# A change to a kernel

A Trainium2 kernel in raw Bass. Each change is traced through the code before it is run; then its result is given, and at the end why.

## The inputs

From the reference program:

~~~python
kernel_name = 'mk_perceiver_d1_seqx_r4_6d8b02'
~~~

The reference program's inputs, by name, type and shape:

~~~text
x: float32 [4, 256, 256]
ctx_768: float32 [4, 4096, 192]
L0_xattn_Wq: float32 [256, 256]
L0_xattn_bq: float32 [256]
L0_xattn_Wk: float32 [192, 256]
L0_xattn_bk: float32 [256]
L0_xattn_Wv: float32 [192, 256]
L0_xattn_bv: float32 [256]
L0_xattn_Wo: float32 [256, 256]
L0_xattn_bo: float32 [256]
L0_attn_Wk: float32 [256, 256]
L0_attn_Wq: float32 [256, 256]
L0_attn_Wv: float32 [256, 256]
L0_attn_Wo: float32 [256, 256]
L0_attn_bo: float32 [256]
L0_attn_kln_g: float32 [16]
L0_attn_kln_b: float32 [16]
L0_attn_qln_g: float32 [16]
L0_attn_qln_b: float32 [16]
L0_ffn_slot_init: float32 [64, 256]
L0_ffn_w1: float32 [512, 128]
L0_ffn_b1: float32 [128]
L0_ffn_w2: float32 [128, 64]
L0_ffn_b2: float32 [64]
L0_ffn_tau: float32 [1]
L0_ffn_Wih: float32 [768, 256]
L0_ffn_Whh: float32 [768, 256]
L0_ffn_bih: float32 [768]
L0_ffn_bhh: float32 [768]
L0_ffn_wq: float32 [256, 64]
L0_ffn_bq: float32 [64]
L0_ffn_wk: float32 [256, 64]
L0_ffn_bk: float32 [64]
L0_ffn_wv: float32 [256, 256]
L0_ffn_bv: float32 [256]
L0_ffn_ln_g: float32 [256]
L0_ffn_ln_b: float32 [256]
L0_ffn_wvp: float32 [256, 256]
L0_ffn_bvp: float32 [256]
L0_ffn_wo: float32 [256, 256]
L0_ffn_bo: float32 [256]
~~~

## The kernel

This version passes the check below. Parts that the changes do not touch are left out, as marked.

~~~python
from contextlib import ExitStack
import concourse.bass as bass
from concourse import mybir
ALU = mybir.AluOpType
ACT = mybir.ActivationFunctionType
F32 = mybir.dt.float32
BF16 = mybir.dt.bfloat16
I32 = mybir.dt.int32
AX = mybir.AxisListType
P = 128
B, T, D = 4, 256, 256
S, C = 4096, 192
H = 16
DH = D // H
VW = DH + 1
NT = B * T // P
QT = T // P
# ... lines 18 to 21 left out
NQ = B * H // 4
UQ = 64
# ... lines 24 to 28 left out
NX = 16
CLIP = 10000.0
EPS = 1e-5
SL = 64
FH = 128
QS = D // 4
NEAR = 9800.0
def build(nc, a, out):
    with ExitStack() as ctx:
        def sb(name, shape, dt=F32):
            return ctx.enter_context(nc.sbuf_tensor(name, shape, dt))
        banks = ctx.enter_context(ExitStack())
        def psum(name, n=1):
            shape = [P, 512] if n == 1 else [P, n, 512]
            return banks.enter_context(nc.psum_tensor(name, shape, F32))
        def sem(name):
            return ctx.enter_context(nc.semaphore(name))
        st = [psum(f"st{n}") for n in range(3)]
        mxb = [psum(f"mx{n}") for n in range(2)]
        acc = psum("acc")
        misc = psum("misc")
        kps = psum("kps")
        banks.close()
        setA, setB = psum("setA", 4), psum("setB", 4)
        x_sb = sb("x_sb", [P, NT, D])
        xn = sb("xn", [P, NT, D])
        xnT = sb("xnT", [P, 2, B * T])
        o_sb = sb("o_sb", [P, B, QT, D])
        v_raw = sb("v_raw", [P, 64 * H * VW])
        v4 = v_raw[:, :].rearrange("p (t h d) -> p t h d", t=64, d=VW)
        kst = sb("kst", [P, 4, RB * 512], BF16)
        qst = sb("qst", [P, 12, T], BF16)
        prob = sb("prob", [P, 8, 512])
# ... lines 62 to 68 stand in the diff
        wv = sb("wv", [P, 2, D])
        wq = sb("wq", [P, 2, D])
        bq = sb("bq", [P, 2])
# ... lines 72 to 75 left out
        kspare = (o_sb[:, 1:4, :, :].rearrange("p b q d -> p (b q d)").bitcast(BF16)
# ... lines 77 to 91 left out
        accs = sb("accs", [P, T])
# ... lines 93 to 101 left out
        stats = sb("stats", [P, NT, 6])
        mv = sb("mv", [P, NT, 2])
        rstd = sb("rstd", [P, NT, 2])
        ident = sb("ident", [P, P])
# ... lines 106 to 108 left out
        epsc = sb("epsc", [P, 1])
        onescol = sb("onescol", [P, 1])
        cflat = ctx4[:, :, :, :].rearrange("p a n t -> p (a n t)")
        ones = cflat[0:1, 0:512]
# ... lines 113 to 117 left out
        slotT = wqflat[:, 0:256].rearrange("p (c s) -> p c s", c=2)
# ... lines 119 to 124 left out
        b2t = sb("b2t", [P, SL])
        pre = sb("pre", [P, 1])
        top8 = sb("top8", [P, NT, 8])
# ... lines 128 to 135 stand in the diff
        wt = {}
        at = 0
        for name, c, n in (("L0_xattn_Wo", 2, D), ("attn_WkqT", 2, 2 * D), ("attn_WvT", 2, D), ("attn_WoT", 2, D),
                           ("L0_ffn_w1", 4, FH), ("L0_ffn_w2", 1, SL), ("ffn_WihT", 2, 3 * D),
                           ("ffn_WhhT", 2, 3 * D), ("L0_ffn_wq", 2, QS), ("L0_ffn_wk", 2, QS),
                           ("L0_ffn_wv", 2, D), ("L0_ffn_wvp", 2, D), ("L0_ffn_wo", 2, D)):
            wt[name] = late[:, at:at + c * n].rearrange("p (c n) -> p c n", c=c)
# ... lines 143 to 146 left out
        v2o = o_sb[:, :, :, :].rearrange("p b q d -> p (b q) d")
# ... lines 148 to 159 left out
        hsum = free_k[:, 9472:9728].rearrange("p (t h) -> p t h", t=NT)
        hvar = free_k[:, 9728:9984].rearrange("p (t h) -> p t h", t=NT)
        hsd = free_k[:, 9984:10240].rearrange("p (t h) -> p t h", t=NT)
# ... lines 163 to 168 stand in the diff
        halfones = sb("halfones", [P, 2, 2 * DH])
        hT = kqc.rearrange("p t h d -> p (t h d)")[:, 0:1024]
# ... lines 171 to 200 left out
        kscr = nc.dram_tensor("kscr", [D, 3, B * S], BF16, kind="Internal").ap()
# ... lines 202 to 210 left out
        x_in, x_rest, w_in, wv_in, wq_in, bo_in, x_bias = (
            sem(n) for n in ("x_in", "x_rest_in", "w_in", "wv_in", "wq_in", "bo_in", "x_bias"))
        consts, rest_set, bqs_set = sem("consts"), sem("rest_set"), sem("bqs_set")
        ln_st, ln_ag, ln_sq, ln_rc, ln_xn = (sem(f"ln_{n}") for n in ("stats", "aggr", "sqrt", "recip", "out"))
        xnT_ps, xnT_act, xnT_dve = sem("xnT_ps"), sem("xnT_act"), sem("xnT_dve")
# ... lines 216 to 229 left out
        pv_done, acc_out, fin_ps, fin_rcp, head_out = (
            sem(n) for n in ("pv_done", "acc_out", "fin_ps", "fin_rcp", "head_out"))
        stored = sem("stored")
        rows_in, late_in, small_in = sem("rows_in"), sem("late_in"), sem("small_in")
        gb_ps, gb_out = sem("gb_ps"), sem("gb_out")
        out_ps, x_new = sem("out_ps"), sem("x_new")
# ... lines 236 to 239 left out
        v2_zero, a_ps, a_max, a_part, sel_set, shT_ps, shT_out, a_exp, p_used, o2_rc, o2_out = (
            sem(f"a_{n}") for n in ("zero", "ps", "max", "part", "sel", "shT_ps", "shT_out", "exp", "p_used",
                                    "o_recip", "o_out"))
        sm_out, cv_out, tau_out, g_pre_ps, g_pre_out = (
# ... lines 244 to 288 left out
        def _(sp):
# ... lines 290 to 319 left out
            def load_block(n):
# ... lines 321 to 324 left out
                src = kscr[r0:r0 + 64, :, b * S + k * 512:b * S + (k + 1) * 512]
# ... lines 326 to 333 left out
            def load_q(q):
                b, r0, to = q // 4, 64 * (q % 4), 4 * (q % 3)
# ... lines 336 to 381 left out
            for q in range(NQ):
                for k in range(8):
# ... lines 384 to 398 left out
                    if q == 1 and k == 1:
# ... lines 400 to 404 left out
                        sp.dma_start(tau[:, 0:1], a["L0_ffn_tau"].rearrange("(o n) -> o n", o=1)
                                     .to_broadcast([P, 1])).then_inc(small_in, 16)
                        sp.dma_start(b2t[:, :], a["L0_ffn_b2"].rearrange("(o n) -> o n", o=1)
                                     .to_broadcast([P, SL])).then_inc(small_in, 16)
                        with nc.allow_non_contiguous_dma("short vectors onto partitions"):
                            for n, name in enumerate(("L0_attn_kln_g", "L0_attn_kln_b", "L0_attn_qln_g",
# ... lines 411 to 413 left out
                            for n, name in enumerate(("L0_ffn_ln_g", "L0_ffn_ln_b", "L0_ffn_bvp")):
                                sp.dma_start(colv[:, n, :],
                                             a[name].rearrange("(c p) -> p c", p=P)).then_inc(small_in, 16)
                    if q == 12 and k == 2:
                        for c in (NCH - 2, NCH - 1):
                            sp.wait_ge(*written(c))
# ... lines 420 to 425 stand in the diff
            for n in range(4):
                sp.wait_ge(x_new, 8 + n + 1)
                sp.dma_start(out[n].rearrange("(q p) d -> p q d", p=P), x_sb[:, 2 * n:2 * n + 2, :]).then_inc(stored, 16)
            sp.wait_ge(stored, 16 * 4)
        @block.gpsimd
        def _(pool):
            pool.memset(ident[:, :], 0.0).then_inc(consts, 1)
            pool.memset(epsc[:, :], EPS).then_inc(consts, 1)
            pool.wait_ge(consts, 2)
            pool.affine_select(out=ident[:, :], in_=ident[:, :], compare_op=ALU.not_equal, fill=1.0, base=0,
# ... lines 436 to 463 left out
            def add_bias(k):
                pool.wait_ge(ln_xn, NT * (k + 1))
                for n in range(4):
                    xs = x_sb[:, 2 * n:2 * n + 2, :]
# ... lines 468 to 543 left out
            pool.wait_ge(pv_done, 16 * NQ)
            pool.memset(low_vh[:, 0:2048], 0.0).then_inc(sel_set, 1)
            pool.memset(v2e, 0.0).then_inc(v2_zero, 1)
            pool.wait_ge(xnT_ps, 8)
# ... lines 548 to 552 left out
            pool.tensor_tensor(lexp, lexp, lsum[:, :, 1:2].to_broadcast([P, NT, SL]), ALU.mult).then_inc(l_sum, 1)
        @block.scalar
        def _(act):
            act.dma_start(x_sb[:, 0:2, :], a["x"][0].rearrange("(q p) d -> p q d", p=P)).then_inc(x_in, 16)
# ... lines 557 to 559 left out
            act.dma_start(wv[:, 0, :], a["L0_xattn_Wv"][0:P, :]).then_inc(wv_in, 16)
            act.dma_start(wv[0:C2, 1, :], a["L0_xattn_Wv"][P:C, :]).then_inc(wv_in, 16)
            act.dma_start(wv[C2:C2 + 1, 1, :], a["L0_xattn_bv"].rearrange("(o n) -> o n", o=1)).then_inc(wv_in, 16)
# ... lines 563 to 577 stand in the diff
                               ACT.Copy).then_inc(xnT_act, 1)
            def queries(b):
                act.wait_ge(bqs_set, 1)
                act.wait_ge(q_ps, b + 1)
                for g in range(2):
                    act.activation(q_sb[:, g, b * T:(b + 1) * T], misc[:, g * T:(g + 1) * T], ACT.Identity,
                                   bias=bqs[:, g:g + 1], scale=DH ** -0.5).then_inc(q_full, 1)
            def k_first(c):
# ... lines 586 to 588 left out
                act.activation(parts_of(c)[:, :, 0, :], bank_of_k(c)[:, :].rearrange("p (g t) -> p g t", g=2),
                               ACT.Copy).then_inc(k_1, 1)
            def v_copy(bank, c):
# ... lines 592 to 594 left out
                if c >= 32:
                    act.wait_ge(pv_done, 16 * (4 * (c // 16 - 1) - 1) + c % 16 + 1)
# ... lines 597 to 608 left out
            def save_acc(q):
                act.wait_ge(pv_done, 16 * (q + 1))
                wait(act, fin_ps, q)
                act.activation(accs[:, :], acc[:, 0:T], ACT.Copy).then_inc(acc_out, 1)
# ... lines 613 to 619 left out
            def load_first(n):
                act.wait_ge(*written(2 * n))
                act.wait_ge(*written(2 * n + 1))
                src = kscr[0:64, :, n * 512:(n + 1) * 512]
# ... lines 624 to 668 left out
            act.activation(pre[:, :], epsc[:, :], ACT.Exp)
# ... lines 670 to 676 left out
            act.wait_ge(consts, 7)
            for n in range(NU):
# ... lines 679 to 685 stand in the diff
                if t == 4 and q > 0:
                    save_acc(q - 1)
                if t == 6:
                    low_bound(q, 1)
                if t % 8 == 5:
# ... lines 691 to 694 left out
                    if c is not None:
                        v_copy(kps, c)
                if t == 60 and q + 1 < NQ:
# ... lines 698 to 708 stand in the diff
                act.wait_ge(kq_ps, t + 1)
                if t >= 4:
# ... lines 711 to 713 left out
            def values_out(n):
                act.wait_ge(v2_ps, n + 1)
                act.wait_ge(v2_zero, 2)
                for e, v2 in enumerate((v2e, v2o)):
                    act.activation(
                        v2[:, 2 * n:2 * n + 2, :].rearrange("p t (h e d) -> p t h e d", e=2, d=DH)[:, :, :, e, :],
                        four[n][:, :].rearrange("p (t h e d) -> p t h e d", t=2, e=2, d=DH)[:, :, :, e, :],
                        ACT.Copy).then_inc(v2_out, 1)
            def head_sd(n):
                half = slice(4 * n, 4 * n + 4)
                act.wait_ge(kq_var, half.stop)
                act.activation(hsd[:, half, :], hvar[:, half, :], ACT.Sqrt, bias=epsc[:, :],
                               scale=1.0 / DH).then_inc(kq_sd, 1)
# ... lines 727 to 735 left out
            act.wait_ge(gb_out, 1)
            for m in range(4):
                act.wait_ge(kqT_ps, 2 * m + 2)
                for e in range(2):
                    act.activation((qeT, qoT)[e][:, :, m * T:(m + 1) * T],
                                   (acc, kps, st[1], mxb[0])[m][:, :].rearrange("p (g t) -> p g t", g=2), ACT.Identity,
                                   bias=gbp[:, 1 + e, 1:2], scale=gbp[:, 1 + e, 0:1]).then_inc(qT_out, 1)
            act.wait_ge(sel_set, 14)
            def shift_turned(b):
                at = (setB[:, 0:2, 3 * P:4 * P], setA[:, 2:4, 3 * P:4 * P])[b // 3]
                act.wait_ge(a_max, 8 * b + 14) if b < 3 else act.wait_ge(shT_ps, 1)
                act.activation(shT[:, b * T:(b + 1) * T].rearrange("p (n q) -> p n q", n=2), at,
                               ACT.Copy).then_inc(shT_out, 1)
            for b in range(3):
                shift_turned(b)
            for n in range(16):
                act.wait_ge(a_ps, 16 + n + 1)
                if n >= 2:
                    act.wait_ge(p_used, n - 1)
# ... lines 755 to 762 stand in the diff
                act.wait_ge(h_ps, n + 1)
                act.activation(hT[:, n * 512:(n + 1) * 512], (mxb[1], acc)[n][:, :], ACT.Gelu,
                               bias=cvec[:, :]).then_inc(h_out, 1)
# ... lines 766 to 769 left out
            for r in range(2):
                act.wait_ge(g_ps, r + 1)
                act.activation(rz[:, r, :], (mxb[0], misc)[r][:, :], ACT.Sigmoid).then_inc(g_rz, 1)
# ... lines 773 to 776 left out
            for n in range(2):
                act.wait_ge(alT_ps, n + 1)
                act.activation(alphaT[:, n, :], (acc, st[0])[n][:, 0:T], ACT.Copy).then_inc(alT_out, 1)
            act.wait_ge(v4_ps, 1)
            act.activation(vs4.rearrange("p r d -> p (r d)"), mxb[1][:, :], ACT.Copy).then_inc(v4_out, 1)
# ... lines 782 to 789 left out
        def _(dve):
# ... lines 791 to 797 left out
            def k_rest(c):
                dve.wait_ge(k_1, c + 1)
                wait(dve, k_3, c - 1)
                dve.tensor_tensor(kres[:, c % 2, :, :], bank_of_k(c)[:, :].rearrange("p (g t) -> p g t", g=2),
                                  parts_of(c)[:, :, 0, :], ALU.subtract).then_inc(k_r, 1)
            def norm_part(first, end):
                for j in range(first, end):
                    dve.bn_stats(stats[:, j, :], x_sb[:, j, :]).then_inc(ln_st, 1)
                for j in range(first, end):
                    dve.wait_ge(ln_st, j + 1)
                    dve.bn_aggr(mv[:, j, :], stats[:, j, :]).then_inc(ln_ag, 1)
            def norm_scale(first, end, n):
                dve.wait_ge(ln_sq, n)
                dve.reciprocal(rstd[:, first:end, 1], rstd[:, first:end, 0]).then_inc(ln_rc, 1)
                dve.wait_ge(ln_rc, n)
# ... lines 813 to 822 stand in the diff
                                st[2][:, :].rearrange("p (c t) -> p c t", c=2)).then_inc(xnT_dve, 1)
            def reduce_unit(n):
                q, m = n // UQ, n % UQ
# ... lines 826 to 830 left out
            def shift_step(q, t):
                if t == 52:
                    dve.wait_ge(max_red, UQ * (q + 1))
                    dve.reduce_max(rowmax[:, :, :], mxp[:, q % 2, :, :, :], AX.X).then_inc(m_row, 1)
                elif t == 53:
# ... lines 836 to 883 left out
            def normalise(q):
# ... lines 885 to 888 left out
                to = o_sb[:, q // 4, :, 64 * (q % 4):64 * (q % 4) + 64].rearrange("p n (j d) -> p n j d", j=4)
# ... lines 890 to 911 left out
            dve.wait_ge(ln_sq, 2)
            dve.reciprocal(rstd[:, 2:NT, 1], rstd[:, 2:NT, 0]).then_inc(ln_rc, 1)
            for m in range(AHEAD):
# ... lines 915 to 918 left out
                if m % 2 == 0 and 4 <= m < 16:
                    j = m // 2
                    dve.wait_ge(ln_rc, 2)
                    dve.tensor_scalar(xn[:, j, :], x_sb[:, j, :], mv[:, j, 0:1], rstd[:, j, 1:2],
                                      ALU.subtract, ALU.mult).then_inc(ln_xn, 1)
                for b in (1, 3):
                    if m == after_fill(26 + 4 * b):
                        turned_early(b)
                for c in range(16, KLEAD):
# ... lines 928 to 933 stand in the diff
                    reduce_unit(n + AHEAD)
                if t == 0:
                    dve.wait_ge(flag_abs, q + 1)
                    wait(dve, clip_done, UQ * q)
# ... lines 938 to 946 left out
                if q + 1 < NQ:
                    shift_step(q + 1, t)
                elif t == 2:
# ... lines 950 to 993 stand in the diff
                dve.reduce_sum(hvar[:, t, :], sq[:, t % 4, :, :], AX.X).then_inc(kq_var, 1)
            def kq_recip(half):
                dve.wait_ge(kq_sd, half + 1)
                dve.reciprocal(hrs[:, 4 * half:4 * half + 4, :], hsd[:, 4 * half:4 * half + 4, :]).then_inc(kq_rs, 1)
            def kq_scale(t):
                dve.wait_ge(kq_rs, t // 4 + 1)
                dve.tensor_tensor(kqc[:, t, :, :], ring[t % 4][:, :].rearrange("p (h d) -> p h d", d=DH),
                                  hrs[:, t, :].unsqueeze(2).to_broadcast([P, 2 * H, DH]), ALU.mult).then_inc(kq_n, 1)
            def keys_out(m):
                dve.wait_ge(kqT_ps, 2 * m + 1)
                dve.tensor_scalar(kT[:, :, m * T:(m + 1) * T],
                                  (mxb[1], misc, st[0], st[2])[m][:, :].rearrange("p (g t) -> p g t", g=2),
                                  gbp[:, 0, 0:1], gbp[:, 0, 1:2], ALU.mult, ALU.add).then_inc(kT_out, 1)
# ... lines 1007 to 1019 left out
            def a_maxima(n):
                b, r = n // 4, n % 4
                bank = (setB, setA)[n % 2]
# ... lines 1023 to 1041 left out
            def a_norm(u):
                bank, inv = setA[:, u % 2, :], arcp[u % 2]
# ... lines 1044 to 1046 left out
                dve.reciprocal(inv[:, :], bank[:, T:2 * T]).then_inc(o2_rc, 1)
                dve.wait_ge(o2_rc, u + 1)
                dve.tensor_tensor(xnT[:, u % 2, (u // 2) * T:(u // 2 + 1) * T], bank[:, 0:T], inv[:, :],
                                  ALU.mult).then_inc(o2_out, 1)
# ... lines 1051 to 1055 left out
            add = add_norm(1, (st[2], mxb[0], st[2], mxb[0]))
            for u in range(8):
                a_norm(u)
                if u in (2, 4, 6):
                    add(u // 2 - 1)
# ... lines 1061 to 1067 stand in the diff
                                     b2t[:, :].unsqueeze(1).to_broadcast([P, NT, SL]), ALU.mult,
                                     ALU.add).then_inc(lg_out, 1)
            dve.wait_ge(lg_out, 1)
# ... lines 1071 to 1073 left out
            dve.tensor_tensor(e8, top8[:, :, :], top8[:, :, 0:1].to_broadcast([P, NT, 8]), ALU.subtract).then_inc(l_sub, 1)
            dve.tensor_tensor(lsub, lg, top8[:, :, 0:1].to_broadcast([P, NT, SL]), ALU.subtract).then_inc(l_sub, 1)
            for t in range(NT):
                if t == 4:
# ... lines 1078 to 1080 left out
                    dve.reciprocal(lsum[:, :, 1], lsum[:, :, 0]).then_inc(l_sum, 1)
# ... lines 1082 to 1134 left out
            dve.wait_ge(ln_sq, 7)
            dve.reciprocal(rstd[:, 0:2, 1], rstd[:, 0:2, 0]).then_inc(ln_rc, 1)
            dve.wait_ge(ln_rc, 7)
            for r in range(2):
                dve.tensor_scalar(y[:, r, :], y[:, r, :], mv[:, r, 0:1], rstd[:, r, 1:2],
                                  ALU.subtract, ALU.mult).then_inc(ln_xn, 1)
            dve.wait_ge(yT_ps, 1)
            for c in range(2):
                dve.tensor_scalar(yT[:, c, :], st[0][:, c * T:(c + 1) * T], colv[:, 0, c:c + 1], colv[:, 1, c:c + 1],
                                  ALU.mult, ALU.add).then_inc(yT_out, 1)
            dve.wait_ge(sv_ps, 1)
            for m in range(2):
                dve.tensor_scalar(svT[:, m, :], st[1][:, m * T:(m + 1) * T], colv[:, 2, m:m + 1], None,
                                  ALU.add).then_inc(sv_out, 1)
            for n in range(4):
                dve.wait_ge(out_ps, 8 + n + 1)
                dve.wait_ge(x_bias, 8 + n + 1)
                xs = x_sb[:, 2 * n:2 * n + 2, :].rearrange("p t d -> p (t d)")
# ... lines 1153 to 1168 stand in the diff
                pe.wait_ge(ln_xn, 2 * (b + 1))
                if b > 0:
                    pe.wait_ge(xnT_act, 1 + (b - 1) // 2)
                    wait(pe, xnT_dve, b // 2)
                for c in range(2):
                    for j in range(2):
                        tr = pe.matmul(st[2][:, (2 * c + j) * P:(2 * c + j + 1) * P], normed(2 * b + j, c), ident[:, :],
                                       start=True, stop=True)
                tr.then_inc(xnT_ps, 1)
            def queries(b):
                pe.wait_ge(xnT_act, 1 + b // 2)
                wait(pe, xnT_dve, (b + 1) // 2)
# ... lines 1181 to 1247 left out
            def spread_low(q, pair):
# ... lines 1249 to 1254 left out
                pe.matmul(misc[:, :], shrow[0:99, :], qst[0:99, at:at + 2, :].rearrange("p j t -> p (j t)"),
                          start=True, stop=True).then_inc(low_ps, 1)
            def values(q, k):
                pe.wait_ge(exp_done, UQ * q + 4 * k + 4)
                pe.wait_ge(clip_done, UQ * q + 4 * k + 4)
# ... lines 1260 to 1262 left out
                if k == 0:
                    wait(pe, acc_out, q)
                    if q == 0:
                        pe.wait_ge(k_r, KLEAD)
                for n in range(2 * k, 2 * k + 2):
# ... lines 1268 to 1274 stand in the diff
                pe.wait_ge(acc_out, q + 1)
                wait(pe, head_out, 2 * q)
                pe.wait_ge(low_set, min(2 * q + 4, 2 * NQ))
                for qt in range(QT):
                    mm = pe.matmul(misc[:, qt * P:(qt + 1) * P], accs[:, qt * P:(qt + 1) * P], ident[:, :],
                                   start=True, stop=True)
# ... lines 1281 to 1288 stand in the diff
                    pe.wait_ge(small_in, 16 * 13)
                    pe.wait_ge(sm_out, 2)
                    pe.wait_ge(max_red, NU)
                    for c in range(2):
                        pe.matmul(mxb[0][:, 8:9], wt["L0_ffn_w1"][:, 2 + c, :], smean[:, 1, c:c + 1], start=(c == 0),
                                  stop=False)
                    pe.matmul(mxb[0][:, 8:9], bias["L0_ffn_b1"], ones[0:1, 0:1], start=False, stop=True)
                    for n in range(3):
# ... lines 1297 to 1313 stand in the diff
                early_k(0, g)
            pe.wait_ge(consts, 3)
# ... lines 1316 to 1356 left out
            for n in range(NU):
# ... lines 1358 to 1370 left out
                if t % 8 in (0, 4):
# ... lines 1372 to 1380 left out
                    if c is not None:
# ... lines 1382 to 1385 left out
                        project_v(kps, ctx4[:, 2 + c % 2, :, :], g)
                if t == 59 and q + 1 < NQ:
                    turn_shift(q + 1, 0)
                if t == 61 and q + 1 < NQ:
                    turn_shift(q + 1, 1)
                if q == NQ - 1:
                    slot_products(t)
            values(NQ - 1, 15)
            finish(NQ - 1)
            def keep_busy(n, bank):
# ... lines 1396 to 1418 stand in the diff
                if t >= 4:
                    pe.wait_ge(kq_n, t - 3)
                for c in range(2):
                    mm = pe.matmul(ring[t % 4][:, :], xnT[:, c, t * P:(t + 1) * P], wt["attn_WkqT"][:, c, :],
                                   start=(c == 0), stop=(c == 1))
                mm.then_inc(kq_ps, 1)
            def own_values(t):
                for c in range(2):
                    mm = pe.matmul(four[t // 2][:, (t % 2) * D:(t % 2 + 1) * D], xnT[:, c, t * P:(t + 1) * P],
# ... lines 1428 to 1437 stand in the diff
                heads(t)
            for t in range(6, NT):
                own_values(t)
            for m in range(4):
                pe.wait_ge(v2_out, 4 if m == 0 else 8)
                for which in range(2):
                    bank = (four[2 * m + which] if m < 2 else ring[2 * (m - 2) + which])
                    for g in range(2):
                        for j in range(2):
                            t = 2 * m + j
                            pe.wait_ge(kq_n, t + 1)
                            tr = pe.transpose(bank[:, (g * 2 + j) * P:(g * 2 + j + 1) * P],
                                              kqc[:, t, which * H + 8 * g:which * H + 8 * g + 8, :], ident[:, :])
                    tr.then_inc(kqT_ps, 1)
            def a_scores(n):
                b, r = n // 4, n % 4
                g, e = r // 2, r % 2
                bank = (setB, setA)[n % 2]
# ... lines 1456 to 1473 left out
            def a_turn(b, bank):
                pe.wait_ge(a_part, 4 * b + 4)
                for qt in range(QT):
                    tr = pe.matmul(bank[:, qt, 3 * P:4 * P], aparts[:, 2 * b + qt, :], identb[:, :],
# ... lines 1478 to 1533 left out
            def own_out(b):
                pe.wait_ge(o2_out, 2 * b + 2)
                if b >= 2:
                    pe.wait_ge(x_new, 4 + b - 1)
                for j in range(2):
                    t = 2 * b + j
                    for c in range(2):
                        mm = pe.matmul((st[2], mxb[0])[b % 2][:, j * D:(j + 1) * D], xnT[:, c, t * P:(t + 1) * P],
                                       wt["attn_WoT"][:, c, :], start=(c == 0), stop=(c == 1))
                mm.then_inc(out_ps, 1)
# ... lines 1544 to 1547 left out
                if n in (5, 9, 13):
                    own_out(n // 4 - 1)
            pe.wait_ge(a_exp, 16)
# ... lines 1551 to 1560 stand in the diff
                mm.then_inc(h_ps, 1)
            for t in range(NT):
                pe.wait_ge(h_out, t // 4 + 1)
                to = misc[:, t * SL:(t + 1) * SL]
                mm = pe.matmul(to, hT[:, t * P:(t + 1) * P], wt["L0_ffn_w2"][:, 0, :], start=True, stop=True)
            mm.then_inc(lg_ps, 1)
            wih = wt["ffn_WihT"]
            gates = ((mxb[0], kps), (misc, mxb[1]))
# ... lines 1569 to 1588 left out
            for c in range(2):
                for r in range(2):
                    tr = pe.transpose(st[2][:, (c * 2 + r) * P:(c * 2 + r + 1) * P], si[:, r, c * P:(c + 1) * P],
# ... lines 1592 to 1610 left out
            for c in range(2):
                for r in range(2):
# ... lines 1613 to 1615 left out
                    tr = pe.transpose(st[1][:, (c * 2 + r) * P:(c * 2 + r + 1) * P], snew[:, r, c * P:(c + 1) * P],
# ... lines 1617 to 1643 left out
            for r in range(2):
                tr = pe.matmul(misc[:, r * P:(r + 1) * P], att[:, r, :], ident[:, :], start=True, stop=True)
# ... lines 1646 to 1655 left out
            for c in range(2):
                for r in range(2):
                    tr = pe.transpose(st[0][:, (c * 2 + r) * P:(c * 2 + r + 1) * P], y[:, r, c * P:(c + 1) * P],
# ... lines 1659 to 1674 left out
            for r in range(2):
                pe.wait_ge(svo_out, r + 1)
                for j in range(2):
                    for e in range(2):
                        half = slice(e * SL, (e + 1) * SL)
# ... lines 1680 to 1704 left out
~~~

## The check

Each version is built for the chip and then run in the instruction-level simulator with its race detector on. The run must end, and the outputs must be finite and agree with the reference within bounds. A version can fail by a data race, a semaphore race, a deadlock, NaN or inf, wrong values, a read of memory that it has not written, or a refusal by the build. The simulator fills memory that was never written with NaN and refuses most reads of bytes that still belong to an earlier tile.

## Change 1, to the kernel above

~~~diff
--- before.py
+++ after.py
@@ -62,7 +62,7 @@
         xn_p = xn[:, :, :].rearrange("p t d -> p (t d)").rearrange("p (n q) -> p n q", q=512)
         xnT_p = xnT[:, :, :].rearrange("p c t -> p (c t)").rearrange("p (n q) -> p n q", q=512)
         def exps(u):
-            n = u % NX
+            n = u % (NX if u < UQ * (NQ - 1) else 8)
             return prob[:, n, :] if n < 8 else xn_p[:, n - 8, :] if n < 12 else xnT_p[:, n - 12, :]
         ctx4 = sb("ctx4", [P, 4, 2, CH])
         wk = sb("wk", [P, 2, D])
@@ -128,8 +128,7 @@
         top8_flat = top8[:, :, :].rearrange("p t n -> p (t n)")
         bias = {}
         at = 0
-        for name, n in (("L0_ffn_bih", 3 * D), ("L0_ffn_bhh", 3 * D),
-                        ("L0_ffn_b1", FH), ("L0_ffn_bq", QS), ("L0_ffn_bk", QS), ("L0_ffn_bv", D)):
+        for name, n in (("L0_ffn_b1", FH), ("L0_ffn_bq", QS), ("L0_ffn_bk", QS), ("L0_ffn_bv", D)):
             bias[name] = brow[0:1, at:at + n]
             at += n
         late = v_raw[:, 0:8192]
@@ -163,6 +162,7 @@
         hrs = free_k[:, 10240:10496].rearrange("p (t h) -> p t h", t=NT)
         amax = free_k[:, 10496:10624].rearrange("p (t j r) -> p t j r", t=NT, j=4)
         ares = free_k[:, 10624:10752].rearrange("p (t j r) -> p t j r", t=NT, j=4)
+        gate_bias = xn[:, 0:6, :].rearrange("p t d -> p (t d)").rearrange("p (n w) -> p n w", n=2)
         gpre = (wk[:, :, :].rearrange("p c n -> p (c n)"), wv[:, :, :].rearrange("p c n -> p (c n)"))
         hmean = top8_flat
         arcp = (low[:, 0, :], accs[:, :])
@@ -420,6 +420,11 @@
                         for name, row in bias.items():
                             sp.dma_start(row, a[name].rearrange("(o n) -> o n", o=1)).then_inc(rows_in, 16)
                         sp.wait_ge(pv_done, 16 * 12)
+                    if q == NQ - 1 and k == 0:
+                        sp.wait_ge(pv_done, 16 * (NQ - 1))
+                        for n, name in enumerate(("L0_ffn_bih", "L0_ffn_bhh")):
+                            sp.dma_start(gate_bias[:, n, :], a[name].rearrange("(o n) -> o n", o=1)
+                                         .to_broadcast([P, 3 * D])).then_inc(rows_in, 16)
                     if 3 <= 8 * (q - 12) + k < 3 + len(wt):
                         name = list(wt)[8 * (q - 12) + k - 3]
                         sp.dma_start(wt[name], a[name].rearrange("(c p) n -> p c n", p=P)).then_inc(late_in, 16)
@@ -563,15 +568,6 @@
             def deviation(first, end):
                 act.wait_ge(ln_ag, end)
                 act.activation(rstd[:, first:end, 0], mv[:, first:end, 1], ACT.Sqrt, bias=epsc[:, :]).then_inc(ln_sq, 1)
-            def norm_sd(k):
-                split = 4 if k == 1 else 6
-                for half in (slice(0, split), slice(split, NT)):
-                    act.wait_ge(ln_ag, NT * k + half.stop)
-                    act.activation(rstd[:, half, 0], mv[:, half, 1], ACT.Sqrt, bias=epsc[:, :]).then_inc(ln_sq, 1)
-            def turned(k):
-                for n in range(2):
-                    act.wait_ge(xnT_ps, 4 * k + 2 * n + 1)
-                    act.activation(xnT[:, 0, n * 512:(n + 1) * 512], (st[0], st[2])[n][:, :], ACT.Copy).then_inc(xnT_act, 1)
             def turned_early(b):
                 act.wait_ge(xnT_ps, b + 1)
                 act.activation(xnT[:, :, b * T:(b + 1) * T], st[2][:, :].rearrange("p (c t) -> p c t", c=2),
@@ -679,7 +675,7 @@
                 q, t = n // UQ, n % UQ
                 act.wait_ge(st_ps, n + 1)
                 if n >= NX and n % 4 == 0:
-                    act.wait_ge(pv_done, n // 4 - 3)
+                    act.wait_ge(pv_done, n // 4 - (3 if n < UQ * (NQ - 1) + 8 else 1))
                 act.activation(exps(n), st[n % 3][:, :], ACT.Exp).then_inc(exp_done, 1)
                 if t == 2:
                     low_bound(q, 0)
@@ -698,11 +694,16 @@
                     shift_rows(q + 1, 0)
                 if t == 62 and q + 1 < NQ:
                     shift_rows(q + 1, 1)
-            save_acc(NQ - 1)
-            act.wait_ge(head_out, 2 * NQ)
-            turned(1)
-            norm_sd(1)
-            turned(2)
+            def root(k, half):
+                act.wait_ge(ln_ag, NT * k + half.stop)
+                act.activation(rstd[:, half, 0], mv[:, half, 1], ACT.Sqrt, bias=epsc[:, :]).then_inc(ln_sq, 1)
+            def turned_half(k, n):
+                act.wait_ge(xnT_ps, 4 * k + 2 * n + 1)
+                act.activation(xnT[:, 0, n * 512:(n + 1) * 512], (st[0], st[2])[n][:, :], ACT.Copy).then_inc(xnT_act, 1)
+            root(1, slice(0, 6))
+            turned_half(2, 0)
+            root(1, slice(6, NT))
+            turned_half(2, 1)
             ring = (st[0], st[1], st[2], mxb[0])
             four = (mxb[1], acc, misc, kps)
             def square(t):
@@ -755,8 +756,10 @@
                 act.activation(pexp[:, n % 2, :, :], setB[:, :, 0:3 * P], ACT.Exp).then_inc(a_exp, 1)
                 if n == 0:
                     shift_turned(3)
-            norm_sd(2)
-            turned(3)
+            root(2, slice(0, 6))
+            root(2, slice(6, NT))
+            for n in range(2):
+                turned_half(3, n)
             act.activation(pre[:, :], epsc[:, :], ACT.Gelu)
             act.wait_ge(cv_out, 1)
             for n in range(2):
@@ -813,10 +816,9 @@
                 for j in range(first, end):
                     dve.tensor_scalar(xn[:, j, :], x_sb[:, j, :], mv[:, j, 0:1], rstd[:, j, 1:2],
                                       ALU.subtract, ALU.mult).then_inc(ln_xn, 1)
-            def turned(k):
-                for n in range(2):
-                    dve.wait_ge(xnT_ps, 4 * k + 2 * n + 2)
-                    dve.tensor_copy(xnT[:, 1, n * 512:(n + 1) * 512], (st[1], mxb[0])[n][:, :]).then_inc(xnT_dve, 1)
+            def turned_half(k, n):
+                dve.wait_ge(xnT_ps, 4 * k + 2 * n + 2)
+                dve.tensor_copy(xnT[:, 1, n * 512:(n + 1) * 512], (st[1], mxb[0])[n][:, :]).then_inc(xnT_dve, 1)
             def turned_early(b):
                 dve.wait_ge(xnT_ps, b + 1)
                 dve.tensor_copy(xnT[:, :, b * T:(b + 1) * T],
@@ -928,6 +930,30 @@
                     if m == after_fill(55 + 2 * (c - 16)):
                         k_rest(c)
                 shift_step(0, m - LD)
+            def add_norm(k, banks):
+                def add(n):
+                    dve.wait_ge(out_ps, 4 * k + n + 1)
+                    dve.wait_ge(x_bias, 4 * k + n + 1)
+                    xs = x_sb[:, 2 * n:2 * n + 2, :].rearrange("p t d -> p (t d)")
+                    dve.tensor_tensor(xs, xs, banks[n][:, :], ALU.add).then_inc(x_new, 1)
+                    dve.wait_ge(x_new, 4 * k + n + 1)
+                    for j in range(2 * n, 2 * n + 2):
+                        dve.bn_stats(stats[:, j, :], x_sb[:, j, :]).then_inc(ln_st, 1)
+                    for j in range(2 * n, 2 * n + 2):
+                        dve.wait_ge(ln_st, NT * (k + 1) + j + 1)
+                        dve.bn_aggr(mv[:, j, :], stats[:, j, :]).then_inc(ln_ag, 1)
+                return add
+            add = add_norm(0, (mxb[0], mxb[1], kps, acc))
+            def turned_out(n):
+                if n == 0:
+                    dve.wait_ge(pv_done, 16 * (NQ - 1))
+                dve.wait_ge(xnT_ps, 4 + n + 1)
+                dve.tensor_copy(xnT[:, :, n * T:(n + 1) * T], (mxb[0], mxb[1], kps, mxb[1])[n][:, :].rearrange(
+                    "p (c t) -> p c t", c=2)).then_inc(xnT_dve, 1)
+            def scale(first, end):
+                for j in range(first, end):
+                    dve.tensor_scalar(xn[:, j, :], x_sb[:, j, :], mv[:, j, 0:1], rstd[:, j, 1:2],
+                                      ALU.subtract, ALU.mult).then_inc(ln_xn, 1)
             for n in range(NU):
                 q, t = n // UQ, n % UQ
                 if n + AHEAD < NU:
@@ -950,44 +976,44 @@
                     slot_constants()
                 elif t == 4:
                     centre_weights()
-                elif t == 14:
+                elif t == 8:
                     dve.wait_ge(gb_ps, 1)
                     dve.tensor_scalar(gbp[:, :, :].rearrange("p n k -> p (n k)"), mxb[0][:, 0:6], D ** -0.25, None,
                                       ALU.mult).then_inc(gb_out, 1)
                     dve.tensor_copy(cvec[:, :], mxb[0][:, 8:9]).then_inc(cv_out, 1)
-                elif t == 40:
+                elif t == 16:
+                    dve.wait_ge(rows_in, 16 * (len(bias) + 2))
                     dve.wait_ge(g_pre_ps, 1)
-                    for n in range(2):
-                        dve.tensor_copy(gpre[n], (mxb[1], kps)[n][:, :]).then_inc(g_pre_out, 1)
+                    dve.tensor_tensor(gpre[0], mxb[1][:, :], gate_bias[:, 0, 0:2 * D], ALU.add).then_inc(g_pre_out, 1)
+                    dve.wait_ge(g_pre_out, 1)
+                    dve.tensor_tensor(gpre[0], gpre[0], gate_bias[:, 1, 0:2 * D], ALU.add).then_inc(g_pre_out, 1)
+                elif t == 18:
+                    turned_out(0)
+                elif t == 20:
+                    dve.wait_ge(g_pre_ps, 2)
+                    dve.tensor_copy(gpre[1][:, 0:D], gate_bias[:, 0, 2 * D:3 * D]).then_inc(g_pre_out, 1)
+                    dve.tensor_tensor(gpre[1][:, D:2 * D], kps[:, D:2 * D], gate_bias[:, 1, 2 * D:3 * D],
+                                      ALU.add).then_inc(g_pre_out, 1)
+                elif t in (24, 28):
+                    turned_out(t // 4 - 5)
+                elif t in (36, 44, 52):
+                    add((t - 36) // 8)
+            dve.wait_ge(pv_done, 16 * NQ)
+            dve.wait_ge(fin_ps, NQ - 1)
+            dve.tensor_copy(accs[:, :], acc[:, 0:T]).then_inc(acc_out, 1)
+            dve.wait_ge(ln_sq, 3)
+            dve.reciprocal(rstd[:, 0:6, 1], rstd[:, 0:6, 0]).then_inc(ln_rc, 1)
+            dve.wait_ge(ln_rc, 3)
+            scale(0, 2)
             take_sums(NQ - 1)
             normalise(NQ - 1)
-            def add_out(k, banks):
-                for n in range(4):
-                    dve.wait_ge(out_ps, 4 * k + n + 1)
-                    dve.wait_ge(x_bias, 4 * k + n + 1)
-                    xs = x_sb[:, 2 * n:2 * n + 2, :].rearrange("p t d -> p (t d)")
-                    dve.tensor_tensor(xs, xs, banks[n][:, :], ALU.add).then_inc(x_new, 1)
-            four = (mxb[1], acc, misc, kps)
-            def add_norm(k, banks):
-                def add(n):
-                    dve.wait_ge(out_ps, 4 * k + n + 1)
-                    dve.wait_ge(x_bias, 4 * k + n + 1)
-                    xs = x_sb[:, 2 * n:2 * n + 2, :].rearrange("p t d -> p (t d)")
-                    dve.tensor_tensor(xs, xs, banks[n][:, :], ALU.add).then_inc(x_new, 1)
-                    dve.wait_ge(x_new, 4 * k + n + 1)
-                    for j in range(2 * n, 2 * n + 2):
-                        dve.bn_stats(stats[:, j, :], x_sb[:, j, :]).then_inc(ln_st, 1)
-                    for j in range(2 * n, 2 * n + 2):
-                        dve.wait_ge(ln_st, NT * (k + 1) + j + 1)
-                        dve.bn_aggr(mv[:, j, :], stats[:, j, :]).then_inc(ln_ag, 1)
-                return add
-            add = add_norm(0, four)
-            turned(1)
-            for n in range(4):
-                add(n)
-            norm_scale(0, 4, 3)
-            norm_scale(4, NT, 4)
-            turned(2)
+            scale(2, 4)
+            turned_out(3)
+            scale(4, 6)
+            turned_half(2, 0)
+            add(3)
+            norm_scale(6, NT, 4)
+            turned_half(2, 1)
             ring = (st[0], st[1], st[2], mxb[0])
             def kq_variance(t):
                 dve.wait_ge(kq_sq, t + 1)
@@ -1061,7 +1087,8 @@
             norm_scale(0, 6, 5)
             add(3)
             norm_scale(6, NT, 6)
-            turned(3)
+            for n in range(2):
+                turned_half(3, n)
             dve.wait_ge(lg_ps, 1)
             dve.wait_ge(tau_out, 4)
             dve.scalar_tensor_tensor(lg, misc[:, :].rearrange("p (t s) -> p t s", t=NT), tau[:, 3:4],
@@ -1153,16 +1180,39 @@
                 dve.tensor_tensor(xs, xs, (st[2], mxb[0], misc, kps)[n][:, :], ALU.add).then_inc(x_new, 1)
         @block.tensor
         def _(pe):
-            def turn(k, src, ready, per):
-                for n in range(4):
-                    half, c = n // 2, n % 2
-                    bank = (st[0], st[1], st[2], mxb[0])[n]
+            def turn_half(k, half):
+                for c in range(2):
+                    bank = (st[0], st[1], st[2], mxb[0])[2 * half + c]
                     for j in range(4):
                         t = half * 4 + j
                         if c == 0:
-                            pe.wait_ge(ready, per(t))
-                        tr = pe.matmul(bank[:, j * P:(j + 1) * P], src(t, c), ident[:, :], start=True, stop=True)
+                            pe.wait_ge(ln_xn, (k - 1) * NT + t + 1)
+                        tr = pe.matmul(bank[:, j * P:(j + 1) * P], normed(t, c), ident[:, :], start=True, stop=True)
                     tr.then_inc(xnT_ps, 1)
+            def turn_out(n):
+                bank = (mxb[0], mxb[1], kps, mxb[1])[n]
+                if n == 0:
+                    pe.wait_ge(gb_out, 1)
+                    pe.wait_ge(cv_out, 1)
+                elif n < 3:
+                    pe.wait_ge(g_pre_out, 2 * n)
+                else:
+                    pe.wait_ge(x_new, 2)
+                pe.wait_ge(head_out, 8 * (n + 1))
+                for c in range(2):
+                    for j in range(2):
+                        tr = pe.matmul(bank[:, (2 * c + j) * P:(2 * c + j + 1) * P], o_sb[:, n, j, c * P:(c + 1) * P],
+                                       ident[:, :], start=True, stop=True)
+                tr.then_inc(xnT_ps, 1)
+            def out_part(n, j):
+                if j == 0:
+                    pe.wait_ge(xnT_dve, 2 + n + 1)
+                t = 2 * n + j
+                for c in range(2):
+                    mm = pe.matmul((mxb[0], mxb[1], kps, acc)[n][:, j * D:(j + 1) * D], xnT[:, c, t * P:(t + 1) * P],
+                                   wt["L0_xattn_Wo"][:, c, :], start=(c == 0), stop=(c == 1))
+                if j:
+                    mm.then_inc(out_ps, 1)
             def normed(t, c):
                 return xn[:, t, c * P:(c + 1) * P]
             def turn_early(b):
@@ -1268,7 +1318,7 @@
                     for j in range(4):
                         h = 4 * (q % 4) + j
                         mm = pe.matmul(acc[32 * j:32 * j + VW, 0:T], v4[:, q // 4 % 2 * 32 + n, h, :],
-                                       exps(4 * (n // 2) + j)[:, n % 2 * T:(n % 2 + 1) * T],
+                                       exps(UQ * q + 4 * (n // 2) + j)[:, n % 2 * T:(n % 2 + 1) * T],
                                        start=(n == 0), stop=(n == 31), skip_group_check=True)
                 mm.then_inc(pv_done, 1)
             def finish(q):
@@ -1281,8 +1331,7 @@
                 mm.then_inc(fin_ps, 1)
             def slot_products(t):
                 whh = wt["ffn_WhhT"]
-                bih, bhh = bias["L0_ffn_bih"], bias["L0_ffn_bhh"]
-                if t == 8:
+                if t == 4:
                     pe.wait_ge(late_in, 16 * len(wt))
                     pe.wait_ge(rows_in, 16 * len(bias))
                     pe.wait_ge(rest_set, 17)
@@ -1297,17 +1346,22 @@
                         mm = pe.matmul(mxb[0][:, 2 * n:2 * n + 2], spread[:, n, :],
                                        gb16[:, 2:4] if n else gb16[:, 0:2], start=True, stop=True)
                     mm.then_inc(gb_ps, 1)
-                elif t in (12, 16):
-                    pe.matmul(mxb[1][:, :], slotT[:, t // 4 - 3, :], whh[:, t // 4 - 3, 0:2 * D], start=(t == 12), stop=False)
+                elif t in (8, 12):
+                    c = t // 4 - 2
+                    mm = pe.matmul(mxb[1][:, :], slotT[:, c, :], whh[:, c, 0:2 * D], start=(c == 0), stop=(c == 1))
+                    if c:
+                        mm.then_inc(g_pre_ps, 1)
+                elif t == 16:
+                    for c in range(2):
+                        mm = pe.matmul(kps[:, D:2 * D], slotT[:, c, :], whh[:, c, 2 * D:3 * D], start=(c == 0),
+                                       stop=(c == 1))
+                    mm.then_inc(g_pre_ps, 1)
+                elif t == 15:
+                    turn_out(0)
                 elif t in (20, 24):
-                    pe.matmul(mxb[1][:, :], ones[0:1, 0:P], (bih, bhh)[t // 4 - 5][:, 0:2 * D], start=False, stop=(t == 24))
-                elif t == 28:
-                    pe.matmul(kps[:, 0:D], ones[0:1, 0:P], bih[:, 2 * D:3 * D], start=True, stop=True)
-                    pe.matmul(kps[:, D:2 * D], slotT[:, 0, :], whh[:, 0, 2 * D:3 * D], start=True, stop=False)
-                elif t == 32:
-                    pe.matmul(kps[:, D:2 * D], slotT[:, 1, :], whh[:, 1, 2 * D:3 * D], start=False, stop=False)
-                    pe.matmul(kps[:, D:2 * D], ones[0:1, 0:P], bhh[:, 2 * D:3 * D], start=False,
-                              stop=True).then_inc(g_pre_ps, 1)
+                    turn_out(t // 4 - 4)
+                elif t in (28, 32, 36, 40, 44, 48):
+                    out_part((t - 28) // 8, t // 4 % 2 == 0)
             pe.wait_ge(rows_set, 4)
             pe.wait_ge(w_in, 16 * 3)
             for g in range(2):
@@ -1396,23 +1450,10 @@
                 for _ in range(n):
                     pe.matmul(bank[:, :], identb[:, :], shT[:, 0:512], start=True, stop=True)
             four = (mxb[1], acc, misc, kps)
-            pe.wait_ge(gb_out, 1)
-            pe.wait_ge(cv_out, 1)
-            pe.wait_ge(g_pre_out, 2)
-            turn(1, lambda t, c: o_sb[:, t // 2, t % 2, c * P:(c + 1) * P], head_out, lambda t: 2 * NQ)
-            pe.wait_ge(xnT_act, 4)
-            pe.wait_ge(xnT_dve, 4)
-            for n in range(4):
-                for j in range(2):
-                    t = 2 * n + j
-                    to = four[n][:, j * D:(j + 1) * D]
-                    for c in range(2):
-                        mm = pe.matmul(to, xnT[:, c, t * P:(t + 1) * P], wt["L0_xattn_Wo"][:, c, :],
-                                       start=(c == 0), stop=(c == 1))
-                mm.then_inc(out_ps, 1)
-            pe.wait_ge(sel_set, 14)
-            keep_busy(9, st[2])
-            turn(2, normed, ln_xn, lambda t: NT + t + 1)
+            turn_out(3)
+            turn_half(2, 0)
+            for j in range(2):
+                out_part(3, j)
             pe.wait_ge(kq_c, 1)
             ring = (st[0], st[1], st[2], mxb[0])
             def heads(t):
@@ -1428,10 +1469,15 @@
                                    wt["attn_WvT"][:, c, :], start=(c == 0), stop=(c == 1))
                 if t % 2:
                     mm.then_inc(v2_ps, 1)
-            pe.wait_ge(xnT_act, 6)
-            pe.wait_ge(xnT_dve, 6)
-            for t in range(4):
-                heads(t)
+            pe.wait_ge(xnT_act, 3)
+            pe.wait_ge(xnT_dve, 7)
+            heads(0)
+            heads(1)
+            turn_half(2, 1)
+            pe.wait_ge(xnT_act, 4)
+            pe.wait_ge(xnT_dve, 8)
+            heads(2)
+            heads(3)
             for t in range(6):
                 own_values(t)
             for t in range(4, NT):
@@ -1551,10 +1597,11 @@
             keep_busy(6, acc)
             own_out(3)
             keep_busy(3, acc)
-            turn(3, normed, ln_xn, lambda t: 2 * NT + t + 1)
+            for half in range(2):
+                turn_half(3, half)
             for n in range(2):
-                pe.wait_ge(xnT_act, 7 + n)
-                pe.wait_ge(xnT_dve, 7 + n)
+                pe.wait_ge(xnT_act, 5 + n)
+                pe.wait_ge(xnT_dve, 9 + n)
                 for c in range(2):
                     mm = pe.matmul(four[n][:, :], wt["L0_ffn_w1"][:, c, :], xnT[:, c, n * 512:(n + 1) * 512],
                                    start=(c == 0), stop=(c == 1))
~~~

### Trace

1. Hunks in order.
- `exps`: the ring is 8 slots for u >= 960.
- `bias`: `bih` and `bhh` are dropped, leaving 4 rows.
- `gate_bias`: a view of `xn[:, 0:6, :]`, 2 x 768 fp32.
- SP: two broadcast DMAs at (15, 0), both on `rows_in`.
- ACT: the helpers are split, the exp wait changes, and the last `save_acc`, the `head_out` wait and `turned(1)` go.
- DVE: `turned_half`, `add_norm` moved up, `turned_out`, `scale`, the gate sums, the last `accs` copy, a new tail.
- PE: `turn_half`, `turn_out`, `out_part`, `exps(UQ * q + ...)`, new slot times, and a new tail without `keep_busy(9, st[2])` and its `sel_set` wait.

2. Ring. Is a slot overwritten while it is still read? Each `values` call raises `pv_done` once and covers four units.
- n=960 takes slot 0, last held by unit 944 (group 236). The wait is 240-3=237, which is enough.
- n=964 takes slots 4-7, last held by 948 (group 237). The wait is 238.
- n=968 reuses slots of 960 (group 240). The wait is 242-1=241.
- n=1020 replaces 1012 (group 253). The wait is 254.

`values` now reads `exps(UQ * q + 4 * (n // 2) + j)`. For q<15, 64q is a multiple of 16, so the slot is the same; for q=15 it is modulo 8, as the exp writes. Could the shorter ring deadlock? The issue point of `values` lies in left-out lines 1358-1370. Only `values(NQ - 1, 15)` follows the loop, so call 14 is issued by t=63. If the spacing is regular, call 0 is issued by t=7, before score 8. No cycle shows.

3. `xn` and `xnT` as exp slots. Slots 8-15 last hold units up to 959, read by groups up to 239. SP waits for `pv_done` 16*15=240 before filling `gate_bias`, and `turned_out(0)` waits for 240 before writing `xnT`. Later exps touch only `prob`. Both regions are free. The width is 6*256=1536=2*768, so the broadcast shape fits.

4. Does PE read stale or mixed DMA state on `rows_in`? The printed increments are
`for name, row in bias.items(): sp.dma_start(row, ...).then_inc(rows_in, 16)` at q=12, k=2: four DMAs, 64 in all. The new ones are
`sp.dma_start(gate_bias[:, n, :], ...).then_inc(rows_in, 16)` at (15, 0): two more, total 96.
DVE waits for `16 * (len(bias) + 2)` = 96, the full total, which is sound. PE at t=4 of q=15 waits for `pe.wait_ge(rows_in, 16 * len(bias))` = 64, now a partial count.

What keeps the last two DMAs from contributing to that 64? They are gated by `pv_done` 240, which PE raises with `values(14, 15)`. No printed wait on `rows_in` precedes that on any engine: the printed wait of SP is for `pv_done`, and `slot_products` runs only for q=15. No printed line orders PE's wait before the issue of the gate DMAs: none makes SP wait for PE's t=4. Issue order on SP does not help: the Trainium skill's DMA page says completion is not FIFO per issuing engine, and that two in-flight DMAs on one semaphore can fill each other's count. If no left-out line orders them, three rows plus one gate DMA, or mixed partial increments, could reach 64 with a bias row missing. In the old code 64 plus the two gate rows was the whole total (6*16=96 against `len(bias)`=6), so that wait was exact. The likely weak point is the increment set of a single wait.

5. Does another PE wait imply that the rows landed? `late_in` 16*13 counts other DMAs, issued after the rows. `rest_set` and `small_in` have other producers; `small_in` is fed at q=1. Pool lines 468-543 are left out, but no shown wait there closes this.

6. `xnT` counts. Four early turns leave `xnT_ps` 4, `xnT_act` 2, `xnT_dve` 2. `turn_out` 0..3 gives `xnT_ps` 5..8; `turned_out` waits for 4+n+1 and brings `xnT_dve` to 3..6. `turn_half(2, *)` gives 9..12. ACT waits for 9 and 11, DVE for 10 and 12, giving `xnT_act` 3, 4 and `xnT_dve` 7, 8, just what PE awaits before the heads. The third round gives 13..16, then 5, 6 and 9, 10. Pool's `wait_ge(xnT_ps, 8)` still follows the last transpose of `o_sb`.

7. Cross waits in the last q. PE t=4 raises `gb_ps`, DVE t=8 raises `gb_out` and `cv_out`, PE t=15 turns block 0, DVE t=18 copies it. PE t=12 feeds DVE t=16, whose second `g_pre_out` frees `mxb[1]` for PE t=20. PE t=16 feeds DVE t=20, freeing `kps` for PE t=24. `out_part(0, 1)` at t=32 precedes `add(0)` at 36; t=40 precedes 44; t=48 precedes 52. Every arrow points forward. `head_out` 8, 16, 24 is met by q 3, 7, 11.

8. PSUM banks. `out_part(0)` overwrites `mxb[0]` only after `xnT_dve` 3, and the same holds for `mxb[1]` at 4 and `kps` at 5. `turn_out(3)` needs `x_new` 2, after `add(1)` read `mxb[1]`. `acc` is taken by `out_part(3)` after `finish(15)`, which awaits `acc_out` 16. That last increment moves to DVE but waits for `fin_ps` 15, which followed `acc_out` 15, so the two incrementing engines are ordered. Each DVE sum has at most one PSUM input. `heads(2)` and `heads(3)` write `st[2]` and `mxb[0]` after `xnT_act` 4 and `xnT_dve` 8.

9. `xnT` reuse. `turned_half(2, 0)` writes columns 0:512 after `xnT_ps` 9 or 10, behind out parts 0-2. `out_part(3)` reads 768:1024, overwritten only after `turn_half(2, 1)`, issued later on PE. `ln_ag` 14 then gives `ln_sq` 3; `scale` brings `ln_xn` to 9..14, then 15, 16. `turn_half(2, 0)` needs 9..12, met before `turned_half(2, 0)` on DVE. No cycle.

10. The removed `sel_set` 14 wait on PE guarded `keep_busy`'s `shT`. ACT still waits for it before writing `shT`; PE's later guards are in left-out lines.

11. Weighing. Counts, banks and the shorter ring hold. The one likely fault on the printed lines is PE's wait for 64 on a semaphore that two later DMAs also raise, with no printed line that orders them. Values would probably come out right in simulated time, but the semaphore check should report that different increments can meet it. The forecast is a semaphore race on `rows_in`; the remaining doubt is whether the detector takes one queue's DMAs as ordered or a left-out line orders them.

Verdict before the run: it fails with a semaphore race (chance of passing: 27 in 100).

### Result

The version passed the check. It also gave the right result on a Trainium2 chip.

## Why change 1 passed

A near version deadlocked:

~~~text
DeadlockException: Deadlock detected!
simulate(): machine quiescent with 57 timeline(s) still parked — deadlock:
  core 0 I-11481: parked on SemWait { wait: SyncWait { sync_type: semaphore, id: 114, ant_name: Some("ln_out"), wait_mode: sem_ge_imm, wait_value: Some(16), wait_reg: None }, receive_overhead_ns: 35 }
  core 0 I-14443: parked on SemWait { wait: SyncWait { sync_type: semaphore, id: 115, ant_name: Some("xnT_ps"), wait_mode: sem_ge_imm, wait_value: Some(9), wait_reg: None }, receive_overhead_ns: 8 }
[cut]
~~~

From that version to this one:

~~~diff
--- before.py
+++ after.py
@@ -1187,5 +1187,5 @@
                         t = half * 4 + j
                         if c == 0:
-                            pe.wait_ge(ln_xn, k * NT + t + 1)
+                            pe.wait_ge(ln_xn, (k - 1) * NT + t + 1)
                         tr = pe.matmul(bank[:, j * P:(j + 1) * P], normed(t, c), ident[:, :], start=True, stop=True)
                     tr.then_inc(xnT_ps, 1)
~~~

The easiest place to break was the new tail, where PE and DVE wait on each other in halves. After round one `ln_xn` is 8. DVE's `scale(0, 2)`, `scale(2, 4)` and `scale(4, 6)` raise it to 14; then `turned_half(2, 0)` waits for `xnT_ps` 10. PE supplies 9 and 10 in `turn_half(2, 0)`, whose line `pe.wait_ge(ln_xn, (k - 1) * NT + t + 1)` asks for 9 to 12. Those are already reachable, so DVE goes on to `norm_scale(6, NT, 4)` and 16. Round three asks for 17 to 24, matching its eight scalings.

The near version has `k * NT + t + 1`. With k = 2 the first wait is 17, but DVE is stuck at 14 until PE turns the half. The message shows `xnT_ps` awaited at 9, which fits ACT's `turned_half(2, 0)`, and `ln_out` (the name of `ln_xn`) awaited at 16, likely Pool's `add_bias(1)` with `NT * (k + 1)`. Both are victims; PE's and DVE's own waits are not among the printed lines. The rule comes from the code's counts, and the message agrees. Gate biases, bank reuse and the 8-slot ring also keep their waits.

The trace in hindsight. The forecast in step 11 went wrong. Step 4 noted that PE waits for 64 on `rows_in` while two later DMAs can raise it to 96, and step 11 concluded that the check "should report that different increments can meet it". That missed that at (15, 0) SP first waits for `st_ps` 968, in the left-out lines, which PE raises at t=7, after its `rows_in` wait at t=4. The run reported nothing: the gate DMAs are issued after PE's wait. The Trainium skill's DMA page does say completion is not FIFO per issuing engine, but the gate DMAs are issued only after PE's wait for 64 has passed, so they cannot fill that count. The passing version still has that wait. The rows are issued at q = 12 and the gate DMAs only after `st_ps` 968 and `pv_done` 240.

Step 9 did recount the deciding place correctly: 9 to 12 needed, 14 available. It was treated as one check among many, although the near version shows that a wrong round index there is enough to deadlock. The counts in steps 2, 6 and 8 hold.

To carry over. When a layer-norm and transpose round is split into halves, recompute each threshold for its round index and confirm that the producer reaches it before its own wait on the consumer. For a partial-count concern on a shared DMA semaphore, check whether the engine that issues the later DMAs has first waited for something that the waiting engine issues after its wait.
